# A change to a kernel

A Trainium2 kernel in raw Bass. Each change is traced through the code before it is run; then its result is given, and at the end why.

## The kernel

This version passes the check below. Parts that the changes do not touch are left out, as marked.

~~~python
import math
from contextlib import ExitStack
import concourse.bass as bass
from concourse import mybir
P = 128
F32 = mybir.dt.float32
F32R = mybir.dt.float32r
BF16 = mybir.dt.bfloat16
I32 = mybir.dt.int32
U32 = mybir.dt.uint32
ALU = mybir.AluOpType
ACT = mybir.ActivationFunctionType
AX = mybir.AxisListType
EPS = 1e-5
SLOPE = 0.01
CUTOFF = 5.0
H = 256
HEADS = 4
DH = H // HEADS
R = 64
LOT = 10
GROUP = 4
SPAN = P * GROUP
BLOCK_TILES = 16
BLOCK = P * BLOCK_TILES
class Turns:
    KINDS = {"now": (1, 1), "next": (2, 1), "after": (3, 1),
             "now16": (16, 16), "next16": (32, 16),
             "tiles": (LOT, LOT), "tiles_before": (0, LOT)}
    def __init__(self, eng, name, kinds):
        self.eng, self.kinds = eng, kinds.split()
        self.now, self.next, self.after, self.now16, self.next16, self.tiles, self.tiles_before = (
            eng.alloc_register(f"{name}_{x}") if x in self.kinds else None
            for x in ("now", "next", "after", "now16", "next16", "tiles", "tiles_before"))
# ... lines 35 to 40 left out
                 "tiles": self.tiles, "tiles_before": self.tiles_before}
        return [(every[kind], kind) for kind in self.kinds]
    def tile(self, j):
        return self.eng.snap(self.tiles, min_val=LOT) + (j + 1)
    def tile_before(self, j):
        return self.eng.snap(self.tiles_before, min_val=0) + (j + 1)
    def reach(self, j):
        self.eng.reg_add(self.reached, self.tiles, j + 1)
        return self.reached
    def reach_before(self, j):
        self.eng.reg_add(self.reached, self.tiles_before, j + 1)
        return self.reached
    def step(self):
        for register, kind in self.registers():
            self.eng.reg_add(register, register, self.KINDS[kind][1])
def gnn_kernel(nc, x, src_tiles, dst_tiles, edge_weight_tiles, src_first, dst_first, attr_groups, n_edges,
               weight, attn_l, attn_r, ln_g, ln_b, wqkv_t, bqkv, wo_t, bo, wd_t, bd, out):
    N = x.shape[0]
    BLOCKS = src_tiles.shape[1] // BLOCK_TILES
    TILES = -(-N // (P * LOT)) * LOT
    NP = TILES * P
    assert NP >= N + P, "a window that starts at the last node stays in the tables"
    LOTS = TILES // LOT
    FULL, REST = N // P, N % P
    TAB = H + 2 * HEADS
    MASKED = BLOCKS * BLOCK - n_edges
    xt_tab = nc.dram_tensor("xt_tab", (NP, TAB), F32, kind="Internal").ap()
    q_tab = nc.dram_tensor("q_tab", (NP, 2 * H), F32, kind="Internal").ap()
    kv_tab = nc.dram_tensor("kv_tab", (NP, 2 * H), F32, kind="Internal").ap()
    sum_tab = nc.dram_tensor("sum_tab", (NP, H), F32, kind="Internal").ap()
    with ExitStack() as top:
        def keep(name, shape, dt):
            return top.enter_context(nc.sbuf_tensor(name, shape, dt))
        x_sb = keep("x_sb", [P, TILES, H], F32)
        ident = keep("ident", [P, P], F32)
# ... lines 76 to 80 left out
        wo = keep("wo", [P, 2, H], F32)
        bo_rep = keep("bo_rep", [P, H], F32)
# ... lines 83 to 90 left out
        with nc.cleanup_on_exit(), ExitStack() as ctx:
            def sb(name, shape, dt):
                return ctx.enter_context(nc.sbuf_tensor(name, shape, dt))
            def psum(name, shape, dt):
                return ctx.enter_context(nc.psum_tensor(name, shape, dt))
            def sem(name):
                return nc.alloc_semaphore(name=name)
# ... lines 98 to 114 left out
            spread = sb("spread", [P, BLOCKS], F32)
# ... lines 116 to 122 left out
            turned_ps = psum("turned_ps", [P, 2, 512], F32)
# ... lines 124 to 135 left out
            go = sem("go")
            angle_ready, sine_ready, bd_zero = sem("angle_ready"), sem("sine_ready"), sem("bd_zero")
            landed, stored = ([sem(f"{n}{j}") for j in range(LOT)] for n in ("landed", "stored"))
            turned, turned_copied, projected, projected_copied, out_free = (
                sem(n) for n in ("turned", "turned_copied", "projected", "projected_copied", "out_free"))
            with nc.Block() as block:
                @block.sync
                def _(sp):
                    sp.dma_start(w_ext[:, :, 0:H], weight.rearrange("(k p) n -> p k n", p=P)).then_inc(w_landed, 16)
                    sp.dma_start(attn[:, 0, :], attn_l.rearrange("h d -> (h d)").partition_broadcast(P)).then_inc(w_landed, 16)
                    sp.dma_start(attn[:, 1, :], attn_r.rearrange("h d -> (h d)").partition_broadcast(P)).then_inc(w_landed, 16)
                    sp.wait_ge(zero_ready, 1)
                    turn = Turns(sp, "sp_project", "now16 tiles")
                    sp.sem_inc(out_free, LOT)
                    def release(j):
                        sp.wait_ge(stored[j], turn.now16)
                        sp.sem_inc(out_free, 1)
                    with sp.Fori(0, LOTS) as lot:
                        sp.dma_start(sum_tab[bass.ds(lot * (LOT * P), LOT * P), :].rearrange("(i p) c -> p i c", p=P),
                                     zeros[:].unsqueeze(1).broadcast_to([P, LOT, H])).then_inc(sums_zeroed, 16)
                        for j in range(LOT):
                            reached = turn.reach(j)
                            sp.wait_ge(go, 1)
                            sp.wait_ge(projected_copied, reached)
                            sp.dma_start(xt_tab[bass.ds(lot * (LOT * P) + j * P, P), :], xt_out[:, j, :]).then_inc(stored[j], 16)
                            if j >= 4:
                                release(j - 4)
                        for j in range(LOT - 4, LOT):
                            release(j)
                        turn.step()
                    sp.wait_ge(sums_zeroed, 16 * LOTS)
                @block.gpsimd
                def _(pool):
# ... lines 169 to 185 left out
                    def load(row, j, rows):
                        reached = turn.reach_before(j)
# ... lines 188 to 195 left out
                    for j in range(LOT):
                        first = ((LOTS - 1) * LOT + j) * P
                        if first < N:
                            rows = min(P, N - first)
                            load(slice(first, first + rows), j, rows)
                @block.scalar
                def _(act):
# ... lines 203 to 232 left out
                    nc.scalar.copy(wd_bias[R:P, :], bd_raw[R:P, :]).then_inc(wd_rounded, 1)
                    act.wait_ge(angle_ready, 1)
                    nc.scalar.activation(phase[:], wrapped[:], ACT.Sin, bias=half_pi[:], scale=-math.pi / CUTOFF).then_inc(sine_ready, 1)
# ... lines 236 to 238 left out
                def _(pe):
                    pe.wait_ge(ident_ready, 2)
                    turn = Turns(pe, "pe_project", "now16 tiles tiles_before")
                    pe.sem_inc(turned, LOT)
                    pe.sem_inc(projected, LOT)
                    def turn_tile(j, lands):
                        if lands:
                            pe.wait_ge(landed[j], turn.now16)
                        wait_slot(pe, turned_copied, j, turn)
                        for k in range(2):
                            last = nc.tensor.transpose(turned_ps[:, j % 2, k * P:(k + 1) * P], x_in[:, j, k * P:(k + 1) * P], ident[:])
                        last.then_inc(turned, 1)
                    def lot_products(lands):
                        turn_tile(0, lands[0])
                        for j in range(LOT):
                            if j + 1 < LOT:
                                turn_tile(j + 1, lands[j + 1])
                            pe.wait_ge(turned_copied, turn.tile(j))
# ... lines 257 to 272 left out
                def _(dve):
# ... lines 274 to 282 left out
                    for a in range(2):
                        for k in range(2):
                            last = nc.vector.tensor_tensor(w_attn[:, a, k, :], w_ext[:, k, 0:H], attn[:, a, :], ALU.mult)
                    then(last)
                    for a in range(2):
                        for k in range(2):
                            last = nc.vector.tensor_reduce(w_ext[:, k, H + a * HEADS:H + (a + 1) * HEADS],
                                                           w_attn[:, a, k, :].rearrange("p (h d) -> p h d", h=HEADS), AX.X, ALU.add)
# ... lines 291 to 298 left out
                    nc.vector.tensor_scalar(ends[:, 0, :], ends[:, 0, :], -1.0, None, ALU.mult).then_inc(ends_ready, 1)
# ... lines 300 to 307 left out
                    then(nc.vector.tensor_scalar(turns_i[:], dist[:], 0.5 / CUTOFF, None, ALU.mult))
                    then(nc.vector.tensor_copy(wrapped[:], turns_i[:]))
                    then(nc.vector.scalar_tensor_tensor(out=wrapped[:], in0=wrapped[:], scalar=-2 * CUTOFF, in1=dist[:], op0=ALU.mult, op1=ALU.add))
                    then(nc.vector.scalar_tensor_tensor(out=wrapped[:], in0=wrapped[:], scalar=-1.0, in1=wrapped[:], op0=ALU.mult, op1=ALU.max))
                    then(nc.vector.tensor_scalar(wrapped[:], wrapped[:], -CUTOFF, None, ALU.add))
                    nc.vector.scalar_tensor_tensor(out=wrapped[:], in0=wrapped[:], scalar=-1.0, in1=wrapped[:], op0=ALU.mult, op1=ALU.max).then_inc(angle_ready, 1)
                    dve.wait_ge(bias_done, 2)
                    nc.vector.tensor_tensor(bias_qkv[:, 0:512], bias_ps[0][:], bqkv_rep[:, 0:512], ALU.add)
                    nc.vector.tensor_tensor(bias_qkv[:, 512:768], bias_ps[1][:, 0:256], bqkv_rep[:, 512:768], ALU.add)
                    for k in range(2):
                        nc.vector.tensor_scalar(wqkv[:, k, :], wqkv[:, k, :], ln_cols[:, 0, k:k + 1], None, ALU.mult)
                    dve.wait_ge(all_ready, 1)
                    nc.vector.tensor_scalar(window_f[:], all_ends[:, 0, :], -1.0, None, ALU.mult)
                    then(nc.vector.tensor_tensor(spread[:], all_ends[:, 1, :], all_ends[:, 0, :], ALU.add))
                    nc.vector.tensor_copy(walk[:, 1, :], window_f[:])
                    then(nc.vector.tensor_copy(spread_i[:], spread[:]))
                    then(nc.vector.tensor_single_scalar(spread_i[:], spread_i[:], 7, ALU.arith_shift_right))
                    nc.vector.tensor_scalar(walk[:, 0, :], spread_i[:], 1, None, ALU.add)
                    then(nc.vector.tensor_copy(spread[:], spread_i[:]))
                    then(nc.vector.tensor_reduce(further[:], spread[:], AX.X, ALU.add))
                    nc.vector.tensor_scalar(total[:], further[:], float(BLOCKS), None, ALU.add)
                    dve.wait_ge(iota_ready, 2)
                    nc.vector.tensor_copy(steps[:], steps_i[:])
                    nc.vector.tensor_copy(iota[:], iota_i[:].unsqueeze(2).broadcast_to([P, P, GROUP]))
                    turn = Turns(dve, "dve_project", "tiles tiles_before")
                    dve.sem_inc(projected_copied, LOT)
                    with dve.Fori(0, LOTS):
                        for j in range(LOT):
                            dve.wait_ge(projected, turn.tile(j))
                            dve.wait_ge(out_free, turn.tile_before(j))
                            nc.vector.tensor_copy(xt_out[:, j, :], xt_ps[:, j % 2, 0:TAB]).then_inc(projected_copied, 1)
                        turn.step()
                    dve.wait_ge(wd_rounded, 3)
                    nc.vector.tensor_tensor(wd_hi_lo[R:P, :], wd_raw[R:P, :], wd_hi_lo[R:P, :], ALU.subtract)
                    nc.vector.tensor_tensor(wd_bias[96:97, :], bd_raw[96:97, :], wd_bias[96:97, :], ALU.subtract)
                    dve.wait_ge(sine_ready, 1)
                    then(nc.vector.tensor_scalar(phase[:], phase[:], -0.5, 0.5, ALU.mult, ALU.add))
                    nc.vector.tensor_tensor(cut[:], cut[:], phase[:], ALU.mult)
        layer0(nc, dict(
            x_sb=x_sb, ident=ident, wqkv=wqkv, bias_qkv=bias_qkv, first_idx=first_idx,
            xt_tab=xt_tab, q_tab=q_tab, kv_tab=kv_tab, TILES=TILES, LOTS=LOTS, TAB=TAB))
        edge_stage(nc, dict(
            ident_bf=ident_bf, iota=iota, steps=steps, src_tiles=src_tiles, dst_f=dst_f, cut=cut, window_f=window_f, walk=walk, total=total,
# ... lines 351 to 357 stand in the diff
    else:
        eng.wait_ge(group, turn.tile_before(LOT - 2 + j))
class Scope:
    def __init__(self, nc, ctx, prefix):
        self.nc, self.ctx, self.prefix = nc, ctx, prefix
    def sb(self, name, shape, dt):
        return self.ctx.enter_context(self.nc.sbuf_tensor(self.prefix + name, shape, dt))
    def psum(self, name, shape, dt):
        return self.ctx.enter_context(self.nc.psum_tensor(self.prefix + name, shape, dt))
    def sem(self, name):
        return self.nc.alloc_semaphore(name=self.prefix + name)
    def sems(self, name, n):
        return [self.sem(f"{name}{j}") for j in range(n)]
def layer0(nc, shared):
    x_sb, ident, wqkv, bias_qkv, first_idx = (shared[n] for n in ("x_sb", "ident", "wqkv", "bias_qkv", "first_idx"))
    xt_tab, q_tab, kv_tab, TILES, LOTS, TAB = (shared[n] for n in ("xt_tab", "q_tab", "kv_tab", "TILES", "LOTS", "TAB"))
    with nc.cleanup_on_exit(), ExitStack() as ctx:
        scope = Scope(nc, ctx, "l0_")
        sb, psum, sem, sems = scope.sb, scope.psum, scope.sem, scope.sems
# ... lines 377 to 386 left out
        stats = sb("stats", [P, LOT, 6], F32)
        mean_var = sb("mean_var", [P, LOT, 2], F32)
        inverse = sb("inverse", [P, LOT], F32)
        rstd = sb("rstd", [P, LOT], F32)
        shift = sb("shift", [P, LOT], F32)
        summed = sb("summed", [P, LOT, H], F32)
# ... lines 393 to 397 left out
        turned_ps = psum("turned_ps", [P, 2, 512], F32)
        q_ps = psum("q_ps", [P, 2, 512], F32)
        kv_ps = psum("kv_ps", [P, 2, 2 * H], F32)
        src_landed, dst_landed = sems("src_landed", LOT), sems("dst_landed", LOT)
        idx_ready = sems("idx_ready", 2)
        scored, leaked, topped, centred, exped, totalled, inverted, alpha_ready = (
            sem(n) for n in ("scored", "leaked", "topped", "centred", "exped", "totalled", "inverted", "alpha_ready"))
        weighed_ready, mixed_ready, sum_ready, stat_ready, x1_ready, stat2_ready, normed_ready = (
            sem(n) for n in ("weighed", "mixed", "sum", "stat", "x1", "stat2", "normed_ready"))
        var_ready, inverse_ready, rstd_ready, shift_ready, var2_ready, inverse2_ready, rstd2_ready, shift2_ready = (
            sem(n) for n in ("var_ready", "inverse_ready", "rstd_ready", "shift_ready", "var2_ready", "inverse2_ready", "rstd2_ready", "shift2_ready"))
        padded, padded2 = sem("padded"), sem("padded2")
        turned, turned_copied, q_done, kv_done, q_copied, q_high, q_low, kv_copied, out_free = (
            sem(n) for n in ("turned", "turned_copied", "q_done", "kv_done", "q_copied", "q_high", "q_low", "kv_copied", "out_free"))
        stored, stored2 = sems("stored", LOT), sems("stored2", LOT)
        go = sem("go")
        with nc.Block() as block:
            @block.gpsimd
            def _(pool):
                turn = Turns(pool, "pool_l0", "now next tiles_before")
                pool.sem_inc(go, 1)
                for s in idx_ready:
                    pool.sem_inc(s, 1)
                def copy_indices(end, lot):
                    nc.gpsimd.tensor_copy(idx[:, end, :], first_idx[:, end, bass.ds(lot * LOT, LOT)]).then_inc(idx_ready[end], 1)
                    pool.wait_ge(go, 1)
                    pool.wait_ge(idx_ready[end], turn.next)
                with pool.Fori(0, LOTS) as lot:
                    pool.wait_ge(scored, turn.now)
                    copy_indices(0, lot)
                    for j in range(LOT):
                        pool.indirect_dma_start(by_src[:, j, :], None, xt_tab,
                                                bass.IndirectOffsetOnAxis(ap=idx[:, 0, j:j + 1], axis=0)).then_inc(src_landed[j], 16)
                    pool.wait_ge(weighed_ready, turn.tile_before(LOT - 1))
                    copy_indices(1, lot)
                    for j in range(LOT):
                        reached = turn.reach_before(j)
                        pool.wait_ge(go, 1)
                        pool.wait_ge(weighed_ready, reached)
                        pool.indirect_dma_start(by_dst[:, j, :], None, xt_tab,
                                                bass.IndirectOffsetOnAxis(ap=idx[:, 1, j:j + 1], axis=0)).then_inc(dst_landed[j], 16)
                    turn.step()
            @block.sync
            def _(sp):
                turn = Turns(sp, "sp_l0", "now16 tiles")
                sp.sem_inc(out_free, 2 * LOT)
                def release(j):
                    sp.wait_ge(stored[j], turn.now16)
                    sp.wait_ge(stored2[j], turn.now16)
                    sp.sem_inc(out_free, 1)
                with sp.Fori(0, LOTS) as lot:
                    for j in range(LOT):
                        reached = turn.reach(j)
                        sp.wait_ge(go, 1)
                        sp.wait_ge(q_low, reached)
                        sp.dma_start(q_tab[bass.ds(lot * (LOT * P) + j * P, P), :], q_out[:, j, :].bitcast(F32)).then_inc(stored[j], 16)
                        reached = turn.reach(j)
                        sp.wait_ge(go, 1)
                        sp.wait_ge(kv_copied, reached)
                        sp.dma_start(kv_tab[bass.ds(lot * (LOT * P) + j * P, P), :], kv_out[:, j, :]).then_inc(stored2[j], 16)
                        if j >= 4:
                            release(j - 4)
                    for j in range(LOT - 4, LOT):
                        release(j)
                    turn.step()
            @block.tensor
            def _(pe):
                turn = Turns(pe, "pe_l0", "tiles tiles_before")
                pe.sem_inc(turned, LOT)
                pe.sem_inc(q_done, LOT)
                pe.sem_inc(kv_done, 2 * LOT)
                with pe.Fori(0, LOTS) as lot:
                    def turn_tile(j):
                        pe.wait_ge(normed_ready, turn.tile(j))
                        wait_slot(pe, turned_copied, j, turn)
                        for k in range(2):
                            last = nc.tensor.transpose(turned_ps[:, j % 2, k * P:(k + 1) * P], normed[:, j, k * P:(k + 1) * P], ident[:])
                        last.then_inc(turned, 1)
                    turn_tile(0)
                    for j in range(LOT):
                        if j + 1 < LOT:
                            turn_tile(j + 1)
                        pe.wait_ge(turned_copied, turn.tile(j))
                        wait_slot(pe, q_copied, j, turn)
                        for k in range(2):
                            last = nc.tensor.matmul(q_ps[:, j % 2, 0:H], normed_t[:, j % 2, k * P:(k + 1) * P], wqkv[:, k, 0:H],
                                                    start=(k == 0), stop=(k == 1))
                        last.then_inc(q_done, 1)
                        wait_slot(pe, kv_copied, j, turn)
                        for k in range(2):
                            last = nc.tensor.matmul(kv_ps[:, j % 2, :], normed_t[:, j % 2, k * P:(k + 1) * P], wqkv[:, k, H:3 * H],
                                                    start=(k == 0), stop=(k == 1))
                        last.then_inc(kv_done, 1)
                    turn.step()
            @block.scalar
            def _(act):
# ... lines 494 to 498 left out
                def copy_turned(j):
                    act.wait_ge(turned, turn.tile_before(j))
                    if j >= 2:
                        act.wait_ge(kv_done, turn.tile(j - 2))
                    else:
                        act.wait_ge(kv_done, turn.tile_before(LOT - 2 + j))
                    nc.scalar.copy(normed_t[:, j % 2, :], turned_ps[:, j % 2, 0:H]).then_inc(turned_copied, 1)
# ... lines 506 to 512 left out
                def root(inverses, scales):
                    act.wait_ge(inverses, turn.next)
                    nc.scalar.activation(rstd[:], inverse[:], ACT.Sqrt).then_inc(scales, 1)
                def first_norm(lot):
                    root(inverse_ready, rstd_ready)
                    act.wait_ge(shift_ready, turn.next)
                    for j in range(LOT):
                        nc.scalar.activation(x_sb[:, bass.ds(lot * LOT + j, 1), :].rearrange("p a c -> p (a c)"), summed[:, j, :], ACT.Identity,
                                             bias=shift[:, j:j + 1], scale=rstd[:, j:j + 1]).then_inc(x1_ready, 1)
                def second_norm(lot):
                    root(inverse2_ready, rstd2_ready)
                    act.wait_ge(shift2_ready, turn.next)
                    for j in range(LOT):
                        reached = turn.reach_before(j)
                        act.wait_ge(go, 1)
                        act.wait_ge(turned, reached)
                        nc.scalar.activation(normed[:, j, :],
                                             x_sb[:, bass.ds(lot * LOT + j, 1), :].rearrange("p a c -> p (a c)"), ACT.Identity,
                                             bias=shift[:, j:j + 1], scale=rstd[:, j:j + 1]).then_inc(normed_ready, 1)
# ... lines 532 to 553 left out
            def _(dve):
# ... lines 555 to 596 left out
                def mix(lot, lagged):
                    for i in range(LOT + 4):
# ... lines 599 to 617 left out
                        if 0 <= i - 4 < LOT:
                            j = i - 4
                            reached = turn.reach(j)
# ... lines 621 to 626 left out
                def front(lot, lagged):
# ... lines 628 to 634 left out
                    for i in range(LOT + 1):
                        if i < LOT:
                            reached = turn.reach(i)
# ... lines 638 to 640 left out
                        if i >= 1:
                            reached = turn.reach(i - 1)
# ... lines 643 to 667 left out
        self.cur, self.prev, self.prev2, self.now16, self.next16, self.now32, self.late32 = (
            eng.alloc_register(f"{name}_{x}") if x in self.kinds else None
            for x in ("cur", "prev", "prev2", "now16", "next16", "now32", "late32"))
# ... lines 671 to 683 left out
    def step(self):
        for register, kind in self.registers():
            self.eng.reg_add(register, register, self.KINDS[kind][1])
def edge_stage(nc, shared):
    ident_bf, iota, steps, src_tiles, dst_f, cut, window_f, walk, total, wd_hi_lo, wd_bias = (
        shared[n] for n in ("ident_bf", "iota", "steps", "src_tiles", "dst_f", "cut", "window_f", "walk", "total", "wd_hi_lo", "wd_bias"))
    q_tab, kv_tab, sum_tab, attr_groups, NP, N, BLOCKS = (
        shared[n] for n in ("q_tab", "kv_tab", "sum_tab", "attr_groups", "NP", "N", "BLOCKS"))
    G = GROUP
    GROUPS = BLOCK_TILES // G
    HALF = BLOCK_TILES // 2
    with nc.cleanup_on_exit(), ExitStack() as ctx:
        scope = Scope(nc, ctx, "e_")
        sb, psum, sem, sems = scope.sb, scope.psum, scope.sem, scope.sems
# ... lines 698 to 712 left out
        sums = sb("sums", [P, H], F32)
# ... lines 714 to 720 left out
        stored, prior_landed, all_stored = sem("stored"), sem("prior_landed"), sem("all_stored")
        high_ready, low_ready, hot_ready, turned, hot_t_ready = (
# ... lines 723 to 726 left out
        silu_dot_ready, attn_ready, summed = (sems(n, GROUPS) for n in ("silu_dot_ready", "attn_ready", "summed"))
        place_ready, cut_ready, sums_ready = sem("place_ready"), sem("cut_ready"), sem("sums_ready")
        go, ones_step, pool_ready, dve_ready = sem("go"), sem("ones_step"), sem("pool_ready"), sem("dve_ready")
# ... lines 730 to 743 left out
        with nc.Block() as block:
            @block.sync
            def _(sp):
# ... lines 747 to 750 left out
                def load_attr(c, t):
                    sp.wait_ge(go, 1)
                    sp.wait_ge(low_ready[c], visit.prev)
                    part = attr_groups[bass.ds(t * (GROUPS * R) + c * R, R), :]
# ... lines 755 to 761 left out
                def rows_of(register):
                    row = nc.s_assert_within(sp.snap(register), 0, NP - P,
# ... lines 764 to 799 left out
            def _(pool):
                visit = Visits(pool, "pool_e", "now16")
                pool.sem_inc(go, 1)
                def gather(k):
                    pool.indirect_dma_start(kv[:, k, :], None, kv_tab,
                                            bass.IndirectOffsetOnAxis(ap=idx[:, k:k + 1], axis=0)).then_inc(kv_landed[k // G][k % G // 2], 16)
                def gather_half(half):
                    pool.wait_ge(go, 1)
                    pool.wait_ge(idx_landed[half], visit.now16)
                    for k in range(half * HALF, (half + 1) * HALF):
                        gather(k)
                nc.gpsimd.memset(idx[:], 0).then_inc(ones_step, 1)
                nc.gpsimd.memset(low[:].bitcast(F32), 0.0).then_inc(ones_step, 1)
                pool.wait_ge(ones_step, 2)
                nc.gpsimd.memset(low[64:65, :, :].bitcast(F32), 1.0).then_inc(ones_step, 1)
                pool.wait_ge(ones_step, 3)
                nc.gpsimd.memset(low[96:97, :, :].bitcast(F32), 1.0).then_inc(pool_ready, 1)
                pool.wait_ge(pool_ready, 1)
                for k in range(2 * G, BLOCK_TILES, 2):
                    gather(k)
                with pool.Fori(0, all_visits(pool)):
                    gather_half(0)
                    gather_half(1)
                    visit.step()
            @block.tensor
            def _(pe):
# ... lines 826 to 840 left out
                def gates(c, p):
# ... lines 842 to 845 left out
                    for k in (2 * p, 2 * p + 1):
                        cols = slice(k * P, (k + 1) * P)
# ... lines 848 to 889 left out
            def _(act):
# ... lines 891 to 909 left out
                def weigh(c):
# ... lines 911 to 914 left out
                    else:
                        act.wait_ge(summed[c - 1], visit.prev)
# ... lines 917 to 920 left out
                def copy_hot(c):
                    act.wait_ge(turned[c], visit.cur)
                    act.wait_ge(q_done[slot(c, 2)][1], visit.of(c, 2))
                    nc.scalar.copy(hot_t[:, c % 2, :, :], hot_ps[:, 0:G, :]).then_inc(hot_t_ready[c], 1)
# ... lines 925 to 942 left out
            def _(dve):
# ... lines 944 to 950 left out
                dve.sem_inc(place_ready, 2)
                dve.sem_inc(cut_ready, 2)
                dve.sem_inc(sums_ready, 1)
# ... lines 954 to 960 left out
                def gate_rows(c, p):
# ... lines 962 to 964 left out
                    nc.vector.tensor_tensor(gated[:, pair(s, p), :], kv[:, pair(s, p), :], gate_ps[:, 2 * p:2 * p + 2, :],
                                            ALU.mult).then_inc(gated_ready[s][p], 1)
                def dot_rows(c, p):
# ... lines 968 to 971 left out
                    for k in (2 * p, 2 * p + 1):
                        rows = gated[:, s * G + k, 0:H]
                        last = nc.vector.tensor_tensor_reduce(rows, rows, q_ps[:, k, :], 1.0, 0.0,
                                                              ALU.mult, ALU.add, dot[:, s * G + k:s * G + k + 1])
                    last.then_inc(dotted[s][p], 1)
                def attend(c):
                    s = slot(c, 3)
                    cols = slice(s * G, (s + 1) * G)
# ... lines 980 to 982 left out
                    nc.vector.tensor_tensor(attn[:, cols], silu_dot[:, cols], cut_now[:, cols], ALU.mult).then_inc(attn_ready[s], 1)
# ... lines 984 to 989 left out
                def low_attr(c):
                    dve.wait_ge(high_ready[c], visit.cur)
                    nc.vector.tensor_tensor(low[0:R, c % 2, :], attr[0:R, c, :], high[0:R, c % 2, :], ALU.subtract).then_inc(low_ready[c], 1)
                def take_sums():
                    dve.wait_ge(stored, visit.now16)
                    dve.wait_ge(go, 1)
                    dve.wait_ge(prior_landed, visit.now16)
                    dve.wait_ge(summed[GROUPS - 1], visit.prev)
                    nc.vector.tensor_tensor(sums[:], sum_ps[:, 0:H], prior[:], ALU.add).then_inc(sums_ready, 1)
                dve.wait_ge(dve_ready, 1)
                dve.wait_ge(pool_ready, 1)
                with dve.Fori(0, BLOCKS) as t:
                    n = visits(dve, t)
                    with dve.Fori(0, n) as r:
                        for c in range(GROUPS):
                            gate_rows(c, 0)
                            if c == 0:
                                dve.wait_ge(hot_ready[GROUPS - 1], visit.prev)
                                nc.vector.tensor_scalar(place[:], dst_f[:, bass.ds(t * BLOCK_TILES, BLOCK_TILES)], window_f[:, bass.ds(t, 1)],
                                                        steps[:, bass.ds(r, 1)], ALU.subtract, ALU.subtract).then_inc(place_ready, 1)
                                dot_rows(c, 0)
                                one_hot(c)
                            else:
                                one_hot(c)
                                dot_rows(c, 0)
                            gate_rows(c, 1)
                            attend(c)
                            low_attr(c)
                            if c == GROUPS - 1:
                                take_sums()
                            dot_rows(c, 1)
                            if c == 2:
                                dve.wait_ge(attn_ready[GROUPS - 1], visit.prev)
                                nc.vector.tensor_copy(cut_now[:], cut[:, bass.ds(t * BLOCK_TILES, BLOCK_TILES)]).then_inc(cut_ready, 1)
                        visit.step()
                for c in range(GROUPS - 1):
                    if c < 2:
                        gate_rows(c, 0)
                    attend(c)
                    if c < 2:
                        dot_rows(c, 0)
                        gate_rows(c, 1)
# ... lines 1032 to 1190 stand in the diff
    import concourse.bacc as bacc
    import numpy as np
    from concourse.bass_utils import run_bass_kernel_spmd
    x = np.ascontiguousarray(x)
    n_nodes, n_edges = x.shape[0], len(src)
    blocks = -(-n_edges // BLOCK)
    tiles = -(-n_nodes // (P * LOT)) * LOT
    def by_tile(values):
        values = np.asarray(values)
        whole = values[:(blocks - 1) * BLOCK].reshape(blocks - 1, BLOCK_TILES, P)
        last = values[n_edges - BLOCK:].reshape(1, BLOCK_TILES, P)
        return np.ascontiguousarray(np.concatenate([whole, last]).transpose(2, 0, 1).reshape(P, blocks * BLOCK_TILES))
    def by_group(values):
        values = np.asarray(values)
        whole = values[:(blocks - 1) * BLOCK].reshape(-1, SPAN, R)
        last = values[n_edges - BLOCK:].reshape(-1, SPAN, R)
        return np.ascontiguousarray(np.concatenate([whole, last]).transpose(0, 2, 1).reshape(-1, SPAN))
    def first_edges(values):
        return np.ascontiguousarray(np.asarray(values)[:tiles * P].reshape(tiles, P).T)
    def columns(values):
# ... lines 1211 to 1229 left out
    result = run_bass_kernel_spmd(nc, [{f"{n}_dram": v for n, v in arrays.items()}], core_ids=[0])
    return result.results[0]["out_dram"]
~~~

## The check

Each version is built for the chip and then run in the instruction-level simulator with its race detector on. The run must end, and the outputs must be finite and agree with the reference within bounds. A version can fail by a data race, a semaphore race, a deadlock, NaN or inf, wrong values, a read of memory that it has not written, or a refusal by the build. The simulator fills memory that was never written with NaN and refuses most reads of bytes that still belong to an earlier tile.

## Change 1, to the kernel above

~~~diff
--- before.py
+++ after.py
@@ -351,7 +351,7 @@
             wd_hi_lo=wd_hi_lo, wd_bias=wd_bias, q_tab=q_tab, kv_tab=kv_tab, sum_tab=sum_tab, attr_groups=attr_groups,
             NP=NP, N=N, BLOCKS=BLOCKS))
         output_stage(nc, dict(
-            x_sb=x_sb, ident=ident, wo=wo, bo_rep=bo_rep, sum_tab=sum_tab, out=out, TILES=TILES, LOTS=LOTS, N=N))
+            x_sb=x_sb, ident=ident, wo=wo, bo_rep=bo_rep, sum_tab=sum_tab, out=out, N=N))
 def wait_slot(eng, group, j, turn):
     if j >= 2:
         eng.wait_ge(group, turn.tile(j - 2))
@@ -1032,159 +1032,166 @@
                         dot_rows(c, 1)
                 take_sums()
 def output_stage(nc, shared):
-    x_sb, ident, wo, bo_rep, sum_tab, out, TILES, LOTS, N = (
-        shared[n] for n in ("x_sb", "ident", "wo", "bo_rep", "sum_tab", "out", "TILES", "LOTS", "N"))
+    x_sb, ident, wo, bo_rep, sum_tab, out, N = (
+        shared[n] for n in ("x_sb", "ident", "wo", "bo_rep", "sum_tab", "out", "N"))
+    COUNT = -(-N // P)
+    SLOTS = 3
+    LOW_ROW = 32
+    BIAS_ROWS = 64
+    C = 6
+    def cut_up(sizes):
+        parts, at = [], 0
+        while at < COUNT:
+            size = min(sizes[min(len(parts), len(sizes) - 1)], COUNT - at)
+            parts.append(range(at, at + size))
+            at += size
+        return parts
+    pieces = cut_up((1, 1, 2, 4, 8))
+    whole = (COUNT - 3) // C
+    chunks = cut_up((C,) * whole + (2,))
+    piece_of = {t: i for i, part in enumerate(pieces) for t in part}
     with nc.cleanup_on_exit(), ExitStack() as ctx:
         scope = Scope(nc, ctx, "o_")
         sb, psum, sem, sems = scope.sb, scope.psum, scope.sem, scope.sems
-        sums = sb("sums", [P, LOT, H], F32)
-        sums_t = sb("sums_t", [P, 2, 2 * P], F32)
-        summed = sb("summed", [P, LOT, H], F32)
-        stats = sb("stats", [P, LOT, 6], F32)
-        mean_var = sb("mean_var", [P, LOT, 2], F32)
-        padded_var = sb("padded_var", [P, LOT], F32)
-        inverse = sb("inverse", [P, LOT], F32)
-        rstd = sb("rstd", [P, LOT], F32)
-        shift = sb("shift", [P, LOT], F32)
-        result = sb("result", [P, LOT, H], F32)
+        sums = sb("sums", [P, COUNT, H], F32)
+        sums_t = sb("sums_t", [P, SLOTS, 2 * P], F32)
+        stats = sb("stats", [P, COUNT, 6], F32)
+        mean_var = sb("mean_var", [P, COUNT, 2], F32)
+        padded_var = sb("padded_var", [P, COUNT], F32)
+        inverse = sb("inverse", [P, COUNT], F32)
+        rstd = sb("rstd", [P, COUNT], F32)
+        shift = sb("shift", [P, COUNT], F32)
+        bias_rows = sb("bias_rows", [BIAS_ROWS, H], F32R)
+        ones_rows = sb("ones_rows", [BIAS_ROWS, P], F32R)
         turned_ps = psum("turned_ps", [P, 2, 512], F32)
-        out_ps = psum("out_ps", [P, 2, 512], F32)
-        landed, stored, go = sems("landed", LOT), sems("stored", LOT), sem("go")
-        turned, turned_copied, done, biased, sum_ready, stat_ready, result_ready, result_free = (
-            sem(n) for n in ("turned", "turned_copied", "done", "biased", "sum_ready", "stat_ready", "result_ready", "result_free"))
+        out_ps = psum("out_ps", [P, SLOTS, 512], F32)
+        landed, stored = sems("landed", len(pieces)), sem("stored")
+        rows_zero, rows_high, rows_ready = sem("rows_zero"), sem("rows_high"), sem("rows_ready")
+        turned, turned_copied, done, sum_ready, stat_ready, result_ready = (
+            sem(n) for n in ("turned", "turned_copied", "done", "sum_ready", "stat_ready", "result_ready"))
         var_ready, padded, inverse_ready, rstd_ready, shift_ready = (
             sem(n) for n in ("var_ready", "padded", "inverse_ready", "rstd_ready", "shift_ready"))
+        def span(part):
+            return slice(part[0], part[-1] + 1)
         with nc.Block() as block:
             @block.sync
             def _(sp):
-                turn = Turns(sp, "sp_o", "tiles_before")
-                with sp.Fori(0, LOTS) as lot:
-                    for j in range(LOT):
-                        reached = turn.reach_before(j)
-                        sp.wait_ge(go, 1)
-                        sp.wait_ge(turned, reached)
-                        sp.dma_start(sums[:, j, :], sum_tab[bass.ds(lot * (LOT * P) + j * P, P), :]).then_inc(landed[j], 16)
-                    turn.step()
-            @block.gpsimd
-            def _(pool):
-                turn = Turns(pool, "pool_o", "now16 tiles")
-                pool.sem_inc(go, 1)
-                pool.sem_inc(result_free, 2 * LOT)
-                def store(row, j, rows):
-                    reached = turn.reach(j)
-                    pool.wait_ge(go, 1)
-                    pool.wait_ge(result_ready, reached)
-                    pool.dma_start(out[row, :], result[0:rows, j, :]).then_inc(stored[j], 16)
-                def release(j):
-                    pool.wait_ge(stored[j], turn.now16)
-                    pool.sem_inc(result_free, 1)
-                with pool.Fori(0, LOTS - 1) as lot:
-                    for j in range(LOT):
-                        store(bass.ds(lot * (LOT * P) + j * P, P), j, P)
-                        if j >= 3:
-                            release(j - 3)
-                    for j in range(LOT - 3, LOT):
-                        release(j)
-                    turn.step()
-                for j in range(LOT):
-                    first = ((LOTS - 1) * LOT + j) * P
-                    if first < N:
-                        rows = min(P, N - first)
-                        store(slice(first, first + rows), j, rows)
-                for j in range(LOT):
-                    if ((LOTS - 1) * LOT + j) * P < N:
-                        pool.wait_ge(stored[j], 16 * LOTS)
+                for i, part in enumerate(pieces):
+                    sp.dma_start(sums[:, span(part), :],
+                                 sum_tab[part[0] * P:(part[-1] + 1) * P, :].rearrange("(i p) c -> p i c", p=P)).then_inc(landed[i], 16)
+                for t in range(COUNT):
+                    rows = min(P, N - t * P)
+                    sp.wait_ge(result_ready, t + 1)
+                    sp.dma_start(out[t * P:t * P + rows, :], sums[0:rows, t, :]).then_inc(stored, 16)
+                sp.wait_ge(stored, 16 * COUNT)
             @block.tensor
             def _(pe):
-                turn = Turns(pe, "pe_o", "now16 tiles tiles_before")
-                pe.sem_inc(turned, LOT)
-                pe.sem_inc(done, LOT)
-                def turn_tile(j):
-                    pe.wait_ge(landed[j], turn.now16)
-                    wait_slot(pe, turned_copied, j, turn)
+                def turn_tile(t):
+                    if t in (part[0] for part in pieces):
+                        pe.wait_ge(landed[piece_of[t]], 16)
+                    if t >= 2:
+                        pe.wait_ge(turned_copied, t - 1)
                     for k in range(2):
-                        last = nc.tensor.transpose(turned_ps[:, j % 2, k * P:(k + 1) * P], sums[:, j, k * P:(k + 1) * P], ident[:])
+                        last = nc.tensor.transpose(turned_ps[:, t % 2, k * P:(k + 1) * P], sums[:, t, k * P:(k + 1) * P], ident[:])
                     last.then_inc(turned, 1)
-                with pe.Fori(0, LOTS):
-                    turn_tile(0)
-                    for j in range(LOT):
-                        if j + 1 < LOT:
-                            turn_tile(j + 1)
-                        pe.wait_ge(turned_copied, turn.tile(j))
-                        wait_slot(pe, biased, j, turn)
-                        for k in range(2):
-                            last = nc.tensor.matmul(out_ps[:, j % 2, 0:H], sums_t[:, j % 2, k * P:(k + 1) * P], wo[:, k, :],
-                                                    start=(k == 0), stop=(k == 1))
-                        last.then_inc(done, 1)
-                    turn.step()
+                turn_tile(0)
+                turn_tile(1)
+                pe.wait_ge(rows_ready, 1)
+                for t in range(COUNT):
+                    if t + 2 < COUNT:
+                        turn_tile(t + 2)
+                    pe.wait_ge(turned_copied, t + 1)
+                    if t >= SLOTS:
+                        pe.wait_ge(sum_ready, t - SLOTS + 1)
+                    nc.tensor.matmul(out_ps[:, t % SLOTS, 0:H], ones_rows[:], bias_rows[:], start=True, stop=False)
+                    for k in range(2):
+                        last = nc.tensor.matmul(out_ps[:, t % SLOTS, 0:H], sums_t[:, t % SLOTS, k * P:(k + 1) * P], wo[:, k, :],
+                                                start=False, stop=(k == 1))
+                    last.then_inc(done, 1)
             @block.scalar
             def _(act):
-                turn = Turns(act, "act_o", "now next tiles tiles_before")
-                act.sem_inc(turned_copied, LOT)
-                act.sem_inc(result_ready, LOT)
-                act.sem_inc(rstd_ready, 1)
-                nc.scalar.preload_act_table(ACT.Sqrt)
-                def copy_turned(j):
-                    act.wait_ge(turned, turn.tile(j))
-                    wait_slot(act, done, j, turn)
-                    nc.scalar.copy(sums_t[:, j % 2, :], turned_ps[:, j % 2, 0:H]).then_inc(turned_copied, 1)
-                def root():
-                    act.wait_ge(inverse_ready, turn.next)
-                    nc.scalar.activation(rstd[:], inverse[:], ACT.Sqrt).then_inc(rstd_ready, 1)
-                def norm(j):
-                    act.wait_ge(shift_ready, turn.now)
-                    act.wait_ge(result_free, turn.tile_before(j))
-                    nc.scalar.activation(result[:, j, :], summed[:, j, :], ACT.Identity, bias=shift[:, j:j + 1],
-                                         scale=rstd[:, j:j + 1]).then_inc(result_ready, 1)
-                for j in range(LOT):
-                    copy_turned(j)
-                root()
-                turn.step()
-                with act.Fori(1, LOTS):
-                    for j in range(LOT):
-                        copy_turned(j)
-                        norm(j)
-                    root()
-                    turn.step()
-                for j in range(LOT):
-                    norm(j)
+                def copy_turned(t):
+                    act.wait_ge(turned, t + 1)
+                    if t >= SLOTS:
+                        act.wait_ge(done, t - SLOTS + 1)
+                    nc.scalar.copy(sums_t[:, t % SLOTS, :], turned_ps[:, t % 2, 0:H]).then_inc(turned_copied, 1)
+                def root(g):
+                    act.wait_ge(inverse_ready, g + 1)
+                    nc.scalar.activation(rstd[:, span(chunks[g])], inverse[:, span(chunks[g])], ACT.Sqrt).then_inc(rstd_ready, 1)
+                def norm(g, t):
+                    if t == chunks[g][0]:
+                        act.wait_ge(shift_ready, g + 1)
+                    nc.scalar.activation(sums[:, t, :], x_sb[:, t, :], ACT.Identity, bias=shift[:, t:t + 1],
+                                         scale=rstd[:, t:t + 1]).then_inc(result_ready, 1)
+                act.wait_ge(rows_zero, 1)
+                for row in (0, LOW_ROW):
+                    last = nc.scalar.copy(bias_rows[row:row + 1, :], bo_rep[row:row + 1, :])
+                last.then_inc(rows_high, 1)
+                for g in range(len(chunks) + 1):
+                    copies = list(chunks[g]) if g < len(chunks) else []
+                    norms = list(chunks[g - 1]) if g else []
+                    for t in copies[:3]:
+                        copy_turned(t)
+                    if g:
+                        root(g - 1)
+                    rest = copies[3:]
+                    while norms or rest:
+                        for t in norms[:2]:
+                            norm(g - 1, t)
+                        for t in rest[:1]:
+                            copy_turned(t)
+                        norms, rest = norms[2:], rest[1:]
             @block.vector
             def _(dve):
-                turn = Turns(dve, "dve_o", "next tiles tiles_before")
-                for s in (biased, sum_ready, stat_ready):
-                    dve.sem_inc(s, LOT)
-                for s in (var_ready, padded, inverse_ready, shift_ready):
-                    dve.sem_inc(s, 1)
-                with dve.Fori(0, LOTS) as lot:
-                    for i in range(LOT + 3):
-                        if i < LOT:
-                            dve.wait_ge(done, turn.tile(i))
-                            dve.wait_ge(result_ready, turn.tile_before(i))
-                            nc.vector.tensor_tensor(summed[:, i, :], out_ps[:, i % 2, 0:H], bo_rep[:], ALU.add).then_inc(biased, 1)
-                        if 0 <= i - 1 < LOT:
-                            j = i - 1
-                            dve.wait_ge(biased, turn.tile(j))
-                            nc.vector.scalar_tensor_tensor(out=summed[:, j, :], in0=x_sb[:, bass.ds(lot * LOT + j, 1), :].rearrange("p a c -> p (a c)"),
-                                                           scalar=2.0, in1=summed[:, j, :], op0=ALU.mult, op1=ALU.add).then_inc(sum_ready, 1)
-                        if 0 <= i - 2 < LOT:
-                            j = i - 2
-                            dve.wait_ge(sum_ready, turn.tile(j))
-                            nc.vector.bn_stats(stats[:, j, :], summed[:, j, :]).then_inc(stat_ready, 1)
-                        if 0 <= i - 3 < LOT:
-                            j = i - 3
-                            reached = turn.reach(j)
-                            dve.wait_ge(go, 1)
-                            dve.wait_ge(stat_ready, reached)
-                            last = nc.vector.bn_aggr(mean_var[:, j, :], stats[:, j, :])
-                    last.then_inc(var_ready, 1)
-                    dve.wait_ge(var_ready, turn.next)
-                    nc.vector.tensor_scalar(padded_var[:], mean_var[:, :, 1], EPS, None, ALU.add).then_inc(padded, 1)
-                    dve.wait_ge(padded, turn.next)
-                    nc.vector.reciprocal(inverse[:], padded_var[:]).then_inc(inverse_ready, 1)
-                    dve.wait_ge(rstd_ready, turn.next)
-                    nc.vector.scalar_tensor_tensor(out=shift[:], in0=mean_var[:, :, 0], scalar=-1.0, in1=rstd[:],
+                def add_rest(t):
+                    dve.wait_ge(done, t + 1)
+                    nc.vector.scalar_tensor_tensor(out=x_sb[:, t, :], in0=x_sb[:, t, :], scalar=2.0, in1=out_ps[:, t % SLOTS, 0:H],
+                                                   op0=ALU.mult, op1=ALU.add).then_inc(sum_ready, 1)
+                def spread(t):
+                    dve.wait_ge(sum_ready, t + 1)
+                    nc.vector.bn_stats(stats[:, t, :], x_sb[:, t, :]).then_inc(stat_ready, 1)
+                def gather_stats(g, t):
+                    dve.wait_ge(stat_ready, t + 1)
+                    last = nc.vector.bn_aggr(mean_var[:, t, :], stats[:, t, :])
+                    if t == chunks[g][-1]:
+                        last.then_inc(var_ready, 1)
+                def invert(g):
+                    cols = span(chunks[g])
+                    dve.wait_ge(var_ready, g + 1)
+                    nc.vector.tensor_scalar(padded_var[:, cols], mean_var[:, cols, 1], EPS, None, ALU.add).then_inc(padded, 1)
+                    dve.wait_ge(padded, g + 1)
+                    nc.vector.reciprocal(inverse[:, cols], padded_var[:, cols]).then_inc(inverse_ready, 1)
+                def shifts(g):
+                    cols = span(chunks[g])
+                    dve.wait_ge(rstd_ready, g + 1)
+                    nc.vector.scalar_tensor_tensor(out=shift[:, cols], in0=mean_var[:, cols, 0], scalar=-1.0, in1=rstd[:, cols],
                                                    op0=ALU.mult, op1=ALU.mult).then_inc(shift_ready, 1)
-                    turn.step()
+                nc.vector.memset(bias_rows[:].bitcast(F32), 0.0)
+                nc.vector.memset(ones_rows[:].bitcast(F32), 0.0).then_inc(rows_zero, 1)
+                dve.wait_ge(rows_zero, 1)
+                for row in (0, LOW_ROW):
+                    nc.vector.memset(ones_rows[row:row + 1, :].bitcast(F32), 1.0)
+                dve.wait_ge(rows_high, 1)
+                nc.vector.tensor_tensor(bias_rows[LOW_ROW:LOW_ROW + 1, :], bo_rep[LOW_ROW:LOW_ROW + 1, :], bias_rows[LOW_ROW:LOW_ROW + 1, :],
+                                        ALU.subtract).then_inc(rows_ready, 1)
+                for g, part in enumerate(chunks):
+                    add_rest(part[0])
+                    if g:
+                        gather_stats(g - 1, chunks[g - 1][-1])
+                        invert(g - 1)
+                    spread(part[0])
+                    for t in part[1:]:
+                        add_rest(t)
+                        if t == part[1] and g:
+                            shifts(g - 1)
+                        gather_stats(g, t - 1)
+                        spread(t)
+                    if len(part) == 1 and g:
+                        shifts(g - 1)
+                last = len(chunks) - 1
+                gather_stats(last, chunks[last][-1])
+                invert(last)
+                shifts(last)
 def kernel(x, src, dst, edge_attr_64, edge_weight, L0_gnn_weight, L0_gnn_attn_l, L0_gnn_attn_r, L1_gnn_ln_g, L1_gnn_ln_b,
            L1_gnn_Wq, L1_gnn_bq, L1_gnn_Wk, L1_gnn_bk, L1_gnn_Wv, L1_gnn_bv, L1_gnn_Wo, L1_gnn_bo,
            L1_gnn_Wdk, L1_gnn_bdk, L1_gnn_Wdv, L1_gnn_bdv):
~~~

### Trace

1. Hunks in order.
 - The call and the unpacking drop `TILES` and `LOTS`.
 - `COUNT`, `pieces`, `chunks` and `piece_of` are added.
 - `sums` becomes `[P, COUNT, H]`, and `summed` and `result` vanish. `sums_t` and `out_ps` get three slots, and the statistics tensors become `COUNT` wide. `bias_rows` and `ones_rows` are new F32R tensors.
 - `sync` loads pieces and stores results, and the gpsimd block is gone.
 - `tensor` adds a bias matmul ahead of the two products.
 - `scalar` fills bias rows, copies turned tiles, takes roots and norms into `sums`.
 - `vector` updates `x_sb` in place and runs statistics by chunk.
 - All loops are unrolled, and the semaphores start from zero with no initial `sem_inc`.

2. Partitioning. N is not printed, so COUNT = 79 serves as a sample. `pieces` has sizes 1, 1, 2, 4, then 8 repeated, the last cut to 7: thirteen pieces. `whole = (79 - 3) // 6` = 12 chunks of 6, covering 0..71, then 2, 2, 2, 1. In general 3 to 8 tiles remain after the sixes, and `min(..., COUNT - at)` bounds the last. Every tile appears once.

3. Loads. Each piece has its own `landed[i]` and one DMA, so the wait for 16 means all of it landed. PE waits at the first tile of each piece, 0, 1, 2, 4, 8, 16 and so on; later tiles of a piece follow in PE order. The source rows end at COUNT*P, at most NP, and the first stage zeroed all NP rows with `zeros`. Neither an unwritten read nor an overrun arises.

4. `turned_ps`, two banks. Can PE overwrite a tile not yet copied? Tile 2 waits `turned_copied >= 1`, so tile 0 is out of bank 0. Tile 40 waits 39, meaning tiles 0..38 are copied. Tile 78 waits 77, meaning through 76. ACT reads tile t only at `turned >= t + 1`, so PE and ACT never share a bank.

5. `sums_t` and `out_ps`, three slots. ACT writes tile 3 at `done >= 1`, and tile 40 at 38 (through tile 37). PE writes `out_ps` tile 3 at `sum_ready >= 1`, and tile 78 at 76 (through tile 75). DVE reads only after `done >= t + 1`. The first of three matmuls has `start=True` and the rest `start=False`, one group per bank. Each bank holds 256 of 512 columns and the total is 2 + 3 banks, within eight. The PSUM page warns that a second first-flag matmul would clear an open group; here each bank's group closes before its next opens.

6. Does K = 64 beside K = 128 break the row-tile warning for one bank? `ones_rows[:]` occupies rows 0..63, and the next operand occupies all 128, overlapping those rows. They are not disjoint row tiles working side by side, and the Trainium skill's TensorE page says matmuls start and complete in program order. The sum is accumulated in order.

7. Bias rows. DVE zeroes both tensors; the second memset increments `rows_zero`, and DVE is FIFO, so the first precedes it. ACT waits, then copies bo into rows 0 and 32, rounded to F32R. DVE sets `ones_rows` rows 0 and 32 to 1.0 after its own wait, then after `rows_high` makes row 32 = bo - rounded bo and increments `rows_ready`. PE waits for it. The product is 1*high + 1*low, and the other 62 rows are 0*0 from written zeros. So bo is added once. Both DVE SBUF inputs start at partition 32, the same quadrant. The F32 bitcast memset followed by a rounded copy and a subtraction has the shape of the printed `low` and `wd_bias` handling; the declaration of `wd_bias` is left out.

8. Is the F32R then F32 mix in one group legal? Both write fp32 to PSUM, and each instruction's two operands match: `ones_rows` with `bias_rows`, `sums_t` with `wo`. The Trainium skill does not say that a group must keep one input type. A small build risk stays open.

9. DVE arithmetic. `add_rest` computes 2*x_sb + out_ps in place, one PSUM input, equal to the old 2*x + (product + bo). `spread` waits `sum_ready >= t + 1`. `gather_stats` waits `stat_ready >= t + 1`. For g = 0, tiles 0..4 are aggregated inside the loop; tile 5 is aggregated after `add_rest(6)` and increments `var_ready` to 1. `invert(0)` waits 1, then `padded` 1. `shifts(0)` follows `add_rest(7)` and waits `rstd_ready >= 1`. Chunk columns are disjoint, so the next chunk never disturbs `rstd` or `shift`.

10. Deadlock question at g = 1. ACT copies 6, 7, 8, then `root(0)` waits for `inverse_ready >= 1`. DVE needs `done >= 7` first. PE at t = 6 turns tile 8, waiting `turned_copied >= 7`, which copy 6 supplies. Copy 8 needs `turned >= 9`, reached there, and `done >= 6`. PE at 6 also needs `sum_ready >= 4`, which DVE reached in chunk 0. The root therefore runs. `shifts(0)` needs tile 7 done; PE at 7 turns 9 with `turned_copied >= 8` satisfied, and needs `sum_ready >= 5`. ACT is then free to norm 0 and 1, copy 9, norm 2 and 3, copy 10, and so on. Copy 9 needs `turned >= 10`, supplied at PE trip 7, and `done >= 7`.

11. Middle and tail. Chunk 12 is (72, 73): both are copied before `root(11)`, which DVE enables after tile 72, and `shifts(11)` after tile 73. Final chunk 15 is (78): one copy, then `root(14)`. DVE does `add_rest(78)`, gathers 77, inverts, spreads, and the `len(part) == 1` branch calls `shifts(14)`. ACT norms 76 and 77. The closing calls gather 78, invert and shift as the sixteenth, while ACT's g = 16 pass has no copies and roots and norms 78. PE turns nothing past 78. Every wait has a supplier ahead of it.

12. Can `norm` overwrite `sums[:, t, :]` before PE has transposed it? `shift_ready` for its chunk follows `done` of all its tiles, which follows the transposes, which follow `landed`. Both the load's write and PE's read are ordered ahead. ACT's read of `x_sb` follows `add_rest` by the same chain, and the bn_stats reads too.

13. Stores. SP waits `result_ready >= t + 1`, ACT increments in tile order, and nothing rewrites that slice. `stored` is shared by many DMAs, but the single wait is the full 16*COUNT, which only all of them meet; no partial count is consulted. The last tile stores `rows = N - 78*P` rows only. HWDGE needs no gpsimd, and no wait of the removed block remains.

14. Space. `sums` costs COUNT KiB instead of thirty for three removed tensors, beside TILES KiB in `x_sb`. At the sample this is about 159 KiB plus about 5 KiB of scratch and the kept weights. N and some kept tensors are not printed, so the total cannot be formed. The removed Sqrt preload carries no data; by the ScalarE page the back end places a load before each activation that needs one.

15. Weighing. No ordering fault, arithmetic fault or cycle was found. What remains is space for an unseen N and the builder's view of the mixed-type group. The riskiest new access is ACT's write of the result over `sums`, closed by `act.wait_ge(shift_ready, g + 1)` through `done`. The forecast is that the version passes.

Verdict before the run: it passes the check (chance of passing: 90 in 100).

### Result

The version passed the check. It also gave the right result on a Trainium2 chip.

## Why change 1 passed

A near version deadlocked:

~~~text
DeadlockException: Deadlock detected!
simulate(): machine quiescent with 10 timeline(s) still parked — deadlock:
  Core 0: DVE waits for ACT, ACT waits for DVE.
  The program has branches, so an instruction said to be still to come may never run.
  Core 0: DVE is stuck at I-5832 (TensorScalarPtr, kernel.py:1167): o_rstd_ready (Sem123) is 10 and must be >= 11. ACT I-5463 (Activation, kernel.py:1120) would add 1, but comes 2 instructions after I-5460, where ACT is stuck.
  Core 0: ACT is stuck at I-5460 (Activation, kernel.py:1124): o_shift_ready (Sem124) is 9 and must be >= 10. DVE I-5832 (TensorScalarPtr, kernel.py:1167) would add 1, but DVE is stuck at it.
[cut]
~~~

From that version to this one:

~~~diff
--- before.py
+++ after.py
@@ -1187,4 +1187,6 @@
                         gather_stats(g, t - 1)
                         spread(t)
+                    if len(part) == 1 and g:
+                        shifts(g - 1)
                 last = len(chunks) - 1
                 gather_stats(last, chunks[last][-1])
~~~

The easiest place to break is the end of the chunk walk. Inside `for t in part[1:]`, `shifts(g - 1)` is called only at `t == part[1]`, so a chunk of one tile never reaches it. `cut_up((C,) * whole + (2,))` ends in such a chunk whenever `COUNT` is odd. The lines that keep the count right are `if len(part) == 1 and g:` and `shifts(g - 1)`.

The near version lacks exactly these two lines, and its message fits eleven chunks with a single tile in the last. `o_shift_ready` is 9, so `shifts(0)` to `shifts(8)` ran and `shifts(9)` was never issued. DVE went on to the closing `shifts(last)`, chunk 10, which needs `o_rstd_ready` at 11. ACT was at 10, held at `act.wait_ge(shift_ready, g + 1)` for chunk 9, needing 10, with the root of chunk 10 behind it on its own queue. Each waits for the other.

The deciding rule comes from code and message: the waits count chunks, so every chunk must issue its own `shift_ready` increment before DVE waits for a root that ACT issues after using it. With the branch, chunk 9 gets its shift before the closing calls, ACT norms it and reaches the last root. The version also ran right on the chip.

The trace in hindsight. The forecast was right. Step 11 decided it: its sample of 79 ends in a chunk of one tile, and it names the `len(part) == 1` branch that calls `shifts(14)`, followed by root and closing shift in the right order. Recounted, one figure is wrong: step 14 puts the scratch at about 5 KiB, but at 79 tiles `sums_t` takes 3 KiB, the statistics tensors about 3.7 and the two bias tensors 1.5, about 8 KiB in all, and of its three removed tensors `sums` was only widened. Neither slip changes the forecast. Step 10 closed the other cycle risk, between `root(0)`, the copies and PE. The result settles the doubts of steps 8 and 14: the build took the mixed F32R and F32 group, and the tensors fit. Step 3 rested on the left-out fill of `zeros`, step 7 partly on the left-out declaration of `wd_bias`, and step 14 could not form its sum.

To carry over. When a loop is unrolled into chunks of unequal size and a step is hung on the second element, walk the shortest possible chunk, a single last one included, and count that each chunk still issues every increment its consumers wait for.
